# A change to a kernel

A Trainium2 kernel in raw Bass. Each change is traced through the code before it is run; then its result is given, and at the end why.

## The inputs

From the reference program:

~~~python
kernel_name = 'mk_adj_ffn_d1_adj_r2_494dba'
_drawn_inputs = setup_inputs
def setup_inputs(seed: int=0):
    np.random.seed(seed)
    _w = jnp.asarray
    def _rec_inputs():
        import jax
        import jax.numpy as jnp
        _gk = jax.random.key(seed)
        x = -0.0002928 + 1 * jax.random.normal(jax.random.fold_in(_gk, 1), (32, 256, 256), jnp.float32)
        _a = jax.random.bernoulli(jax.random.fold_in(_gk, 2), 0.0625, (32, 256, 256))
        adj = _a.astype(jnp.int32)
        return (x, adj)
    x, adj = _rec_inputs()
    def _L0_gnn_setup():
        import jax, jax.numpy as jnp
        import numpy as np
        NEG_SLOPE = 0.2
        key = jax.random.key(seed)
        k1, k2, k3, k4, k5 = jax.random.split(key, 5)
        B, N, H = (8, 512, 256)
        node_features = jax.random.normal(k1, (B, N, H), dtype=jnp.float32)
        adjacency_matrix = jax.random.randint(k2, (B, N, N), 0, 2, dtype=jnp.int32)
        scale = 1.0 / np.sqrt(2 * H)
        attn_w_src = jax.random.uniform(k3, (H,), jnp.float32, -scale, scale)
        attn_w_dst = jax.random.uniform(k4, (H,), jnp.float32, -scale, scale)
        attn_b = jax.random.uniform(k5, (1,), jnp.float32, -scale, scale)
        return {'node_features': node_features, 'adjacency_matrix': adjacency_matrix, 'attn_w_src': attn_w_src, 'attn_w_dst': attn_w_dst, 'attn_b': attn_b}
    _L0_gnn_all = _L0_gnn_setup()
    _L0_gnn_in = {k: v for k, v in _L0_gnn_all.items() if k in ('attn_w_src', 'attn_w_dst', 'attn_b')}
    del _L0_gnn_all
    def _L0_ffn_setup():
        import jax, jax.numpy as jnp
        import numpy as np
        H = 256
        FF = 4 * H
        E = 8
        K = 2
        B, S = (4, 2048)
        key = jax.random.key(seed)
        ks = jax.random.split(key, 4)
        s = 0.02
        return {'x': jax.random.normal(ks[0], (B, S, H), dtype=jnp.float32), 'Wg': jax.random.normal(ks[1], (H, E), dtype=jnp.float32) * s, 'bg': jnp.zeros((E,), dtype=jnp.float32), 'W1': jax.random.normal(ks[2], (E, H, FF), dtype=jnp.float32) * s, 'b1': jnp.zeros((E, FF), dtype=jnp.float32), 'W2': jax.random.normal(ks[3], (E, FF, H), dtype=jnp.float32) * s, 'b2': jnp.zeros((E, H), dtype=jnp.float32)}
    _L0_ffn_all = _L0_ffn_setup()
    _L0_ffn_in = {k: v for k, v in _L0_ffn_all.items() if k in ('Wg', 'bg', 'W1', 'b1', 'W2', 'b2')}
    del _L0_ffn_all
    return {'x': x, 'adj': adj, 'L0_gnn_attn_w_src': _L0_gnn_in['attn_w_src'], 'L0_gnn_attn_w_dst': _L0_gnn_in['attn_w_dst'], 'L0_gnn_attn_b': _L0_gnn_in['attn_b'], 'L0_ffn_Wg': _L0_ffn_in['Wg'], 'L0_ffn_bg': _L0_ffn_in['bg'], 'L0_ffn_W1': _L0_ffn_in['W1'], 'L0_ffn_b1': _L0_ffn_in['b1'], 'L0_ffn_W2': _L0_ffn_in['W2'], 'L0_ffn_b2': _L0_ffn_in['b2']}
def setup_inputs(seed=0):
    import zlib
    import numpy as np
    out = dict(_drawn_inputs(seed))
    spreads = {'L0_ffn_bg': (0.0, 0.1), 'L0_ffn_b1': (0.0, 0.35), 'L0_ffn_b2': (0.0, 0.1)}
    factors = {}
    for name, (base, spread) in spreads.items():
        noise = np.random.default_rng([zlib.crc32(name.encode()), seed]).standard_normal(out[name].shape)
        drawn = base * np.exp(spread * noise) if base else spread * noise
        out[name] = jnp.asarray(drawn.astype(out[name].dtype))
    for name, factor in factors.items():
        out[name] = (out[name] * factor).astype(out[name].dtype)
    return out
~~~

## The kernel

This version passes the check below. Parts that the changes do not touch are left out, as marked.

~~~python
from contextlib import ExitStack
import concourse.bass as bass
from concourse import mybir
F32 = mybir.dt.float32
F16 = mybir.dt.float16
BF16 = mybir.dt.bfloat16
I32 = mybir.dt.int32
ALU = mybir.AluOpType
ACT = mybir.ActivationFunctionType
AX = mybir.AxisListType
P = 128
GRAPHS = 32
N = 256
H = 256
E = 8
FF = 1024
RB = N // P
KT = H // P
FT = FF // P
TOKENS = GRAPHS * N
TRASH = P
TILE = 256
SUB = TILE // P
TILES = (2 * TOKENS) // TILE + E - 1
REGION = TOKENS + TILE
NULL_BASE = E * REGION
WORDS = H + 4
EPS = 1e-5
SLOPE = 0.2
BIG = 1e30
WSCALE = 256.0
U = 8
BATCH = 4
COLS = BATCH * RB
HALF = KT * FF
STAGES = 45
class At:
    def __init__(self, unit, m, o):
        self.unit, self.m, self.o = unit, m, o
        self.i = unit * m + o
    def back(self, n):
        return At(self.unit, self.m, self.o - n)
    def slot(self, n):
        return self.o % n
    def turn(self, n):
        return (self.unit // n) * self.m + self.o // n
    def within(self, n):
        return not isinstance(self.i, int) or 0 <= self.i < n
    def past(self, n):
        return not isinstance(self.i, int) or self.i >= n
def capped(value, n):
    return min(value, n) if isinstance(value, int) else value
def build_gat_moe(nc, x, adj, w_src, w_dst, attn_b, w_gate, b_gate, w1, b1, w2, b2, out):
    rows = nc.dram_tensor("expert_rows", [NULL_BASE + TILE, WORDS], F32, kind="Internal").ap()
# ... lines 55 to 60 left out
    with ctx:
        def sb(name, shape, dt):
            return ctx.enter_context(nc.sbuf_tensor(name, shape, dt))[tuple(slice(0, n) for n in shape)]
        def sem(name):
            return ctx.enter_context(nc.semaphore(name))
        ctx.enter_context(nc.allow_non_contiguous_dma(reason="a few small vectors"))
        ctx.enter_context(nc.allow_low_precision(reason="places are whole numbers below 2^24"))
        W = sb("W", [P, E * 4 * HALF], F16)
# ... lines 69 to 88 left out
        rowbuf = row_region[:, :].rearrange("p (c w) -> p c w", w=WORDS)
# ... lines 90 to 109 left out
        before = sb("before", [P, P], BF16)
        minus_eye = sb("minus_eye", [P, RB, N], F32)
        rank = sb("rank", [P, COLS, E], F32)
# ... lines 113 to 133 left out
        ad = [sb(f"ad{i}", [P, RB, 2], F32) for i in range(2)]
        rmax = sb("rmax", [P, RB], F32)
        rz = sb("rz", [P, RB], F32)
        rm = sb("rm", [P, RB], F32)
        ebias = [sb(f"ebias{i}", [P, 2, RB], F32) for i in range(2)]
        rinv = sb("rinv", [P, RB], F32)
        lg = sb("lg", [P, COLS, E], F32)
        lg2 = sb("lg2", [P, COLS, E], F32)
        hit = sb("hit", [P, COLS, E], F32)
        first = sb("first", [P, COLS, E], F32)
        second = sb("second", [P, COLS, E], F32)
        top1 = sb("top1", [P, COLS], F32)
        top2 = sb("top2", [P, COLS], F32)
        rank1 = sb("rank1", [P, COLS], F32)
        rank2 = sb("rank2", [P, COLS], F32)
        sel = sb("sel", [P, COLS, E], BF16)
        gate_e = sb("gate_e", [P, COLS], F32)
        gate_w1 = sb("gate_w1", [P, COLS], F32)
        slot_f = sb("slot_f", [P, COLS, E], F32)
        slot_s = sb("slot_s", [P, COLS, E], F32)
        slot_1 = sb("slot_1", [P, 2 * COLS], I32)
        slot_2 = sb("slot_2", [P, 2 * COLS], I32)
        free_at = sb("free_at", [P, E], F32)
# ... lines 157 to 161 left out
        past = e1_both[:, 0:TILES * (E + 1)].rearrange("p (t e) -> p t e", e=E + 1)
# ... lines 163 to 168 left out
        bank = [ctx.enter_context(nc.psum_tensor(f"bank{i}", [P, 512], F32)) for i in range(4)]
        o_ps = ctx.enter_context(nc.psum_tensor("o_ps", [P, RB, 512], F32))
        bank += [None, None] + [ctx.enter_context(nc.psum_tensor(f"bank{i}", [P, 512], F32)) for i in (6, 7)]
        nfT_ps = bank[0][:, :].rearrange("p (k n) -> p k n", k=KT)
        s_ps = bank[1][:, :].rearrange("p (r n) -> p r n", r=RB)
        probsT_ps = bank[2][:, :].rearrange("p (j n) -> p j n", j=RB)
        xnT_ps = bank[6][:, :].rearrange("p (k n) -> p k n", k=KT)
        small = bank[7]
        ad_ps = small[:, 0:RB * 2].rearrange("p (r a) -> p r a", r=RB)
        lg_ps = bank[3][:, 0:RB * E].rearrange("p (r e) -> p r e", r=RB)
        pre_ps = bank[3][:, 64:64 + COLS * E].rearrange("p (c e) -> p c e", c=COLS)
        tot_ps = bank[3][:, 128:128 + E]
        b1T_ps = small[:, 256:256 + E * FT]
# ... lines 182 to 205 left out
        ad_copied = sem("ad_copied")
        diag_ready = sem("diag_ready")
        mask_ready = sem("mask_ready")
        scores_ready = sem("scores_ready")
        rowmax_steps = sem("rowmax_steps")
        exp_ready = sem("exp_ready")
# ... lines 212 to 220 left out
        logits_copied = sem("logits_copied")
        choose_steps = sem("choose_steps")
        prefix_ready = sem("prefix_ready")
        gate_exp = sem("gate_exp")
        rows_free = sem("rows_free")
        place_steps = sem("place_steps")
# ... lines 227 to 245 left out
        def settle(eng, who):
            eng.sem_inc(passed[who], 1)
        CONSTS = 23
        CHOOSE = 13
        PLACE = 12
        PLAN = 18
        def ticks(eng, tick):
            for k in range(2 * U):
                tick(At(U, k // U, k % U))
            with eng.Fori(2, GRAPHS // U) as m:
                for k in range(U):
                    tick(At(U, m, k))
            for k in range(GRAPHS, STAGES):
                tick(At(U, k // U, k % U))
        SPLIT_STEPS = 2 * ((E - 2 + 1) // 2) + 1
        TURNS = (TILES - SPLIT_STEPS) // 2 - 1
# ... lines 262 to 270 left out
        def w_at(e, part):
            return (e * 4 + part) * HALF
# ... lines 273 to 314 left out
            def tick(k):
                store_x2(k.back(9))
                if not (isinstance(k.i, int) and k.i == 1):
                    load_adj(k.back(1))
                if not (isinstance(k.i, int) and k.i == 0):
                    load_x(k)
                if isinstance(k.i, int) and k.i == U - 1:
                    load_w(0)
                    load_w(1)
                    sp.wait_ge(vconst_done, 1)
                    sp.dma_start(out[TOKENS:TOKENS + TRASH, :], template[:, 0, 0:H]).then_inc(trash_zeroed, 16)
                if isinstance(k.i, int) and k.i == GRAPHS + 2:
                    sp.wait_ge(const_steps, CONSTS)
                    sp.dma_start(rows[NULL_BASE:NULL_BASE + TILE, :].rearrange("(s p) w -> p s w", p=P),
                                 template[:, :, :]).then_inc(padded, 16)
# ... lines 330 to 358 left out
        def _(pool):
            done = [0]
            def const(ins):
                done[0] += 1
                ins.then_inc(const_steps, 1)
                pool.wait_ge(const_steps, done[0])
# ... lines 365 to 399 left out
            def root1(g):
                if g.within(GRAPHS):
                    pool.wait_ge(stats1_steps, 4 * (g.i + 1))
                    if g.past(1):
                        pool.wait_ge(root1_steps, 2 * g.i)
                    settle(pool, "pool")
                    nc.gpsimd.tensor_tensor(var1[:, :], mv1[g.slot(2)][:, :, 1], eps[:, :], ALU.add)\
                        .then_inc(root1_steps, 1)
                    pool.wait_ge(root1_steps, 2 * g.i + 1)
                    if g.past(2):
                        pool.wait_ge(nf_ready, 2 * (g.i - 1))
                    settle(pool, "pool")
                    nc.gpsimd.tensor_tensor(rstd1[g.slot(2)][:, :], var1[:, :], minus_half[:, :], ALU.pow)\
                        .then_inc(root1_steps, 1)
# ... lines 414 to 427 left out
            def scatter(g):
                if g.within(GRAPHS):
                    pool.wait_ge(xn_ready, 2 * (g.i + 1))
                    pool.wait_ge(place_steps, PLACE * (g.turn(BATCH) + 1))
                    settle(pool, "pool")
                    for r in range(RB):
                        c = RB * g.slot(8) + r
                        for places in (slot_1, slot_2):
                            nc.gpsimd.indirect_dma_start(rows, bass.IndirectOffsetOnAxis(ap=places[:, c:c + 1], axis=0),
                                                         rowbuf[:, c, :], None).then_inc(scatter_done[g.slot(8)], 16)
            def free(g):
                if g.within(GRAPHS):
                    pool.wait_ge(scatter_done[g.slot(8)], 64 * (g.turn(8) + 1))
                    pool.sem_inc(rows_free, 1)
            def tick(k):
                scatter(k.back(13))
                root1(k)
                root2(k.back(5))
                free(k.back(13))
            pool.sem_inc(rows_free, 8)
            ticks(pool, tick)
            for i, s in enumerate(x2_stored):
# ... lines 450 to 470 left out
        def _(sc):
            nc_act = nc.scalar.activation
            def exps(g):
                if g.within(GRAPHS):
                    sc.wait_ge(rowmax_steps, 5 * (g.i + 1))
                    if g.past(2):
                        sc.wait_ge(probs_turned, g.i - 1)
                    for r in range(RB):
                        nc_act(e1[g.slot(2)][:, r, :], s_ps[:, r, :], ACT.Exp,
                               bias=ebias[g.slot(2)][:, 0, r:r + 1]).then_inc(exp_ready, 1)
                        nc_act(e2[g.slot(2)][:, r, :], s_ps[:, r, :], ACT.Exp,
                               bias=ebias[g.slot(2)][:, 1, r:r + 1], scale=SLOPE).then_inc(exp_ready, 1)
            def normalise(g):
                if g.within(GRAPHS):
                    sc.wait_ge(shift1_ready, g.i + 1)
                    if g.past(4):
                        sc.wait_ge(attn_ready, g.i - 3)
                    p = g.slot(2)
                    for r in range(RB):
                        nc_act(nf[g.slot(4)][:, r, 0:H], xb[g.slot(8)][:, r, :], ACT.Identity,
                               bias=shift1[p][:, r:r + 1], scale=rstd1[p][:, r:r + 1]).then_inc(nf_ready, 1)
            def copy_nfT(g):
                if g.within(GRAPHS):
                    sc.wait_ge(nfT_ready, g.i + 1)
                    if g.past(2):
                        sc.wait_ge(ad_ready, g.i - 1)
                    nc_act(nfT[g.slot(2)], nfT_ps, ACT.Copy).then_inc(nfT_copied, 1)
            def copy_probsT(g):
                if g.within(GRAPHS):
                    sc.wait_ge(probs_turned, g.i + 1)
                    if g.past(2):
                        sc.wait_ge(attn_ready, g.i - 1)
                    nc_act(probsT[g.slot(2)], probsT_ps, ACT.Copy).then_inc(probsT_ready, 1)
            def normalise2(g):
                if g.within(GRAPHS):
                    sc.wait_ge(shift2_ready, g.i + 1)
                    sc.wait_ge(rows_free, g.i + 1)
                    p = g.slot(2)
                    for r in range(RB):
                        nc_act(rowbuf[:, RB * g.slot(8) + r, 0:H], x2[g.slot(4)][:, r, :], ACT.Identity,
                               bias=shift2[p][:, r:r + 1], scale=rstd2[p][:, r:r + 1]).then_inc(xn_ready, 1)
            def copy_xnT(g):
                if g.within(GRAPHS):
                    sc.wait_ge(xnT_ready, g.i + 1)
                    if g.past(2):
                        sc.wait_ge(logits_ready, g.i - 1)
                    nc_act(xnT[g.slot(2)], xnT_ps, ACT.Copy).then_inc(xnT_copied, 1)
            def gate(b):
                sc.wait_ge(choose_steps, CHOOSE * (b + 1))
                nc_act(gate_e[:, :], gate_e[:, :], ACT.Exp).then_inc(gate_exp, 1)
            def split_hi(q):
                sc.wait_ge(w_in[q % 2], 16 * (q // 2 + 1))
# ... lines 523 to 526 left out
                a = w_at(q // 2, 2 * (q % 2))
                nc_act(W[:, a:a + HALF], stage[q % 2][:, :], ACT.Copy, scale=WSCALE).then_inc(w_hi, 1)
            def tick(k):
                normalise2(k.back(6))
                normalise(k.back(1))
                exps(k.back(3))
                copy_probsT(k.back(4))
                copy_nfT(k.back(1))
                copy_xnT(k.back(6))
                b = k.back(11)
                if k.o % BATCH == 3 and b.within(GRAPHS):
                    gate(b.turn(BATCH))
            sc.wait_ge(const_steps, 3)
            nc_act(gate_e[:, 0:1], ones[:, 0:1], ACT.Exp).then_inc(passed["act"], 1)
            sc.wait_ge(passed["act"], 1)
            ticks(sc, tick)
# ... lines 543 to 584 left out
        def _(dve):
# ... lines 586 to 595 left out
            def stats1(g):
                if g.within(GRAPHS):
                    dve.wait_ge(x_in[g.slot(8)], 16 * (g.turn(8) + 1))
                    if g.past(1):
                        dve.wait_ge(stats1_steps, 4 * g.i)
                    for r in range(RB):
                        v.bn_stats(stat1[:, r, :], xb[g.slot(8)][:, r, :]).then_inc(stats1_steps, 1)
                    dve.wait_ge(stats1_steps, 4 * g.i + 2)
                    if g.past(2):
                        dve.wait_ge(shift1_ready, g.i - 1)
                    settle(dve, "dve")
                    for r in range(RB):
                        v.bn_aggr(mv1[g.slot(2)][:, r, :], stat1[:, r, :]).then_inc(stats1_steps, 1)
            def stats2(g):
                if g.within(GRAPHS):
                    dve.wait_ge(x2_steps, 3 * (g.i + 1))
                    if g.past(1):
                        dve.wait_ge(stats2_steps, 4 * g.i)
                    for r in range(RB):
                        v.bn_stats(stat2[:, r, :], x2[g.slot(4)][:, r, :]).then_inc(stats2_steps, 1)
                    dve.wait_ge(stats2_steps, 4 * g.i + 2)
                    if g.past(2):
                        dve.wait_ge(shift2_ready, g.i - 1)
                    settle(dve, "dve")
                    for r in range(RB):
                        v.bn_aggr(mv2[g.slot(2)][:, r, :], stat2[:, r, :]).then_inc(stats2_steps, 1)
            def shifts1(g):
                if g.within(GRAPHS):
                    dve.wait_ge(root1_steps, 2 * (g.i + 1))
                    if g.past(2):
                        dve.wait_ge(nf_ready, 2 * (g.i - 1))
                    p = g.slot(2)
                    v.scalar_tensor_tensor(out=shift1[p][:, :], in0=mv1[p][:, :, 0], scalar=-1.0, in1=rstd1[p][:, :],
                                           op0=ALU.mult, op1=ALU.mult).then_inc(shift1_ready, 1)
            def shifts2(g):
                if g.within(GRAPHS):
                    dve.wait_ge(root2_steps, 2 * (g.i + 1))
                    if g.past(2):
                        dve.wait_ge(xn_ready, 2 * (g.i - 1))
                    p = g.slot(2)
                    v.scalar_tensor_tensor(out=shift2[p][:, :], in0=mv2[p][:, :, 0], scalar=-1.0, in1=rstd2[p][:, :],
                                           op0=ALU.mult, op1=ALU.mult).then_inc(shift2_ready, 1)
            def mask(g):
                if g.within(GRAPHS):
                    dve.wait_ge(adj_in[g.slot(4)], 16 * (g.turn(4) + 1))
                    if g.past(2):
                        dve.wait_ge(scores_ready, g.i - 1)
                    v.tensor_tensor(noedge[g.slot(2)], adjb[g.slot(4)], minus_eye[:, :, :], ALU.is_equal)\
                        .then_inc(mask_ready, 1)
            def copy_ad(g):
                if g.within(GRAPHS):
                    dve.wait_ge(ad_ready, g.i + 1)
                    v.tensor_tensor(ad[g.slot(2)][:, :, :], ad_ps, ad_bias[:, :, :], ALU.add).then_inc(ad_copied, 1)
            def spread(g):
                if g.within(GRAPHS):
                    dve.wait_ge(ad_copied, g.i + 1)
                    if g.past(2):
                        dve.wait_ge(scores_ready, g.i - 1)
                    v.tensor_tensor(diag[g.slot(2)], ident[:, :].unsqueeze(1).to_broadcast((P, RB, P)),
                                    ad[g.slot(2)][:, :, 1:2].to_broadcast((P, RB, P)), ALU.mult)\
                        .then_inc(diag_ready, 1)
            def row_max(g):
                if not g.within(GRAPHS):
                    return
                n = [0]
                def link(ins):
                    n[0] += 1
                    ins.then_inc(rowmax_steps, 1)
                    dve.wait_ge(rowmax_steps, 5 * g.i + n[0])
                a = ad[g.slot(2)][:, :, 0]
                dve.wait_ge(ad_copied, g.i + 1)
                dve.wait_ge(scores_ready, g.i + 1)
                link(v.tensor_reduce(rmax[:, :], s_ps, AX.X, ALU.max))
                link(v.tensor_tensor(rz[:, :], rmax[:, :], a, ALU.add))
                link(v.scalar_tensor_tensor(out=rm[:, :], in0=rz[:, :], scalar=SLOPE, in1=rz[:, :],
                                            op0=ALU.mult, op1=ALU.max))
                if g.past(2):
                    dve.wait_ge(exp_ready, 4 * (g.i - 1))
                link(v.tensor_tensor(ebias[g.slot(2)][:, 0, :], a, rm[:, :], ALU.subtract))
                link(v.scalar_tensor_tensor(out=ebias[g.slot(2)][:, 1, :], in0=a, scalar=SLOPE, in1=rm[:, :],
                                            op0=ALU.mult, op1=ALU.subtract))
            def join(g):
                if g.within(GRAPHS):
                    dve.wait_ge(exp_ready, 4 * (g.i + 1))
                    p = g.slot(2)
                    v.tensor_tensor(e1[p], e1[p], e2[p], ALU.max).then_inc(probs_ready, 1)
            def residual(g):
                if g.within(GRAPHS):
                    dve.wait_ge(attn_ready, g.i + 1)
                    if g.past(1):
                        dve.wait_ge(x2_steps, 3 * g.i)
                    v.reciprocal(rinv[:, :], o_ps[:, :, H]).then_inc(x2_steps, 1)
                    dve.wait_ge(x2_steps, 3 * g.i + 1)
                    if g.past(4):
                        dve.wait_ge(x2_stored[g.slot(4)], 16 * g.turn(4))
                    if g.past(4):
                        dve.wait_ge(xn_ready, 2 * (g.i - 3))
                    for r in range(RB):
                        v.scalar_tensor_tensor(out=x2[g.slot(4)][:, r, :], in0=o_ps[:, r, 0:H], scalar=rinv[:, r:r + 1],
                                               in1=xb[g.slot(8)][:, r, :], op0=ALU.mult, op1=ALU.add)\
                            .then_inc(x2_steps, 1)
            def copy_logits(g):
                if g.within(GRAPHS):
                    dve.wait_ge(logits_ready, g.i + 1)
                    c = RB * g.slot(BATCH)
                    v.tensor_tensor(lg[:, c:c + RB, :], lg_ps, bg_sb[:, :, :], ALU.add).then_inc(logits_copied, 1)
            def over_experts(a):
                return a.unsqueeze(2).to_broadcast((P, COLS, E))
            def choose(b):
                n = [0]
                def link(ins):
                    n[0] += 1
                    ins.then_inc(choose_steps, 1)
                    dve.wait_ge(choose_steps, CHOOSE * b + n[0])
                dve.wait_ge(logits_copied, BATCH * (b + 1))
                link(v.tensor_reduce(top1[:, :], lg[:, :, :], AX.X, ALU.max))
                link(v.tensor_tensor(hit[:, :, :], lg[:, :, :], over_experts(top1[:, :]), ALU.is_equal))
                link(v.tensor_tensor(hit[:, :, :], hit[:, :, :], rank[:, :, :], ALU.mult))
                link(v.tensor_reduce(rank1[:, :], hit[:, :, :], AX.X, ALU.max))
                link(v.tensor_tensor(first[:, :, :], rank[:, :, :], over_experts(rank1[:, :]), ALU.is_equal))
                link(v.scalar_tensor_tensor(out=lg2[:, :, :].rearrange("p c e -> p (c e)"),
                                            in0=first[:, :, :].rearrange("p c e -> p (c e)"), scalar=-BIG,
                                            in1=lg[:, :, :].rearrange("p c e -> p (c e)"),
                                            op0=ALU.mult, op1=ALU.add))
                link(v.tensor_reduce(top2[:, :], lg2[:, :, :], AX.X, ALU.max))
                link(v.tensor_tensor(hit[:, :, :], lg2[:, :, :], over_experts(top2[:, :]), ALU.is_equal))
                link(v.tensor_tensor(hit[:, :, :], hit[:, :, :], rank[:, :, :], ALU.mult))
                link(v.tensor_reduce(rank2[:, :], hit[:, :, :], AX.X, ALU.max))
                link(v.tensor_tensor(second[:, :, :], rank[:, :, :], over_experts(rank2[:, :]), ALU.is_equal))
                link(v.tensor_tensor(sel[:, :, :], first[:, :, :], second[:, :, :], ALU.add))
                link(v.tensor_tensor(gate_e[:, :], top2[:, :], top1[:, :], ALU.subtract))
                assert n[0] == CHOOSE, n
            def place(b, half):
                n = [0]
                def link(ins):
                    n[0] += 1
                    ins.then_inc(place_steps, 1)
                    dve.wait_ge(place_steps, PLACE * b + n[0])
                mine = slice(half * COLS, (half + 1) * COLS)
                dve.wait_ge(gate_exp, b + 1)
                dve.wait_ge(prefix_ready, b + 1)
                link(v.tensor_tensor(slot_f[:, :, :], pre_ps, free_at[:, :].unsqueeze(1).to_broadcast((P, COLS, E)),
                                     ALU.add))
                link(v.tensor_tensor(free_at[:, :], tot_ps, free_at[:, :], ALU.add))
                link(v.tensor_tensor(slot_s[:, :, :], slot_f[:, :, :], first[:, :, :], ALU.mult))
                link(v.tensor_reduce(slot_1[:, mine], slot_s[:, :, :], AX.X, ALU.add))
                link(v.tensor_tensor(slot_s[:, :, :], slot_f[:, :, :], second[:, :, :], ALU.mult))
                link(v.tensor_reduce(slot_2[:, mine], slot_s[:, :, :], AX.X, ALU.add))
                link(v.tensor_copy(rowbuf[:, mine, H + 3], rank1[:, :]))
                link(v.tensor_scalar(gate_w1[:, :], gate_e[:, :], 1.0, None, ALU.add))
                link(v.reciprocal(gate_w1[:, :], gate_w1[:, :]))
                link(v.tensor_tensor(rowbuf[:, mine, H + 1], gate_e[:, :], gate_w1[:, :], ALU.mult))
                link(v.tensor_tensor(rowbuf[:, mine, H + 2], gate_w1[:, :], rowbuf[:, mine, H + 1], ALU.subtract))
                link(v.tensor_scalar(rowbuf[:, mine, H].bitcast(I32), rowbuf[:, mine, H].bitcast(I32),
                                     2 * BATCH * N, None, ALU.add))
                assert n[0] == PLACE, n
            def tick(k):
                shifts2(k.back(6))
                shifts1(k.back(1))
                row_max(k.back(3))
                copy_ad(k.back(2))
                spread(k.back(2))
                b = k.back(12)
                if k.o % BATCH == 0 and b.within(GRAPHS):
                    place(b.turn(BATCH), (b.o // BATCH) % 2)
                copy_logits(k.back(7))
                residual(k.back(5))
                stats2(k.back(5))
                stats1(k)
                mask(k.back(1))
                join(k.back(3))
                b = k.back(10)
                if k.o % BATCH == 2 and b.within(GRAPHS):
                    choose(b.turn(BATCH))
            ticks(dve, tick)
            n = [0]
            def link(ins):
                n[0] += 1
                ins.then_inc(plan_steps, 1)
                dve.wait_ge(plan_steps, n[0])
            def over_tiles(a, width):
                return a.unsqueeze(1).to_broadcast((P, TILES, width))
# ... lines 778 to 858 left out
        def _(pe):
# ... lines 860 to 863 left out
            def turn_nf(g):
                if g.within(GRAPHS):
                    pe.wait_ge(nf_ready, 2 * (g.i + 1))
                    if g.past(1):
                        pe.wait_ge(nfT_copied, g.i)
                    for r in range(RB):
                        for k in range(KT):
                            ins = tp(nfT_ps[:, k, r * P:(r + 1) * P], nf[g.slot(4)][:, r, k * P:(k + 1) * P],
                                     ident[:, :])
                    ins.then_inc(nfT_ready, 1)
            def attend(g):
                if g.within(GRAPHS):
                    pe.wait_ge(probsT_ready, g.i + 1)
                    if g.past(1):
                        pe.wait_ge(x2_steps, 3 * g.i)
                    for r in range(RB):
                        for j in range(RB):
                            ins = mm(o_ps[:, r, 0:H + 1], probsT[g.slot(2)][:, j, r * P:(r + 1) * P],
                                     nf[g.slot(4)][:, j, 0:H + 1], start=(j == 0), stop=(j == RB - 1))
                    ins.then_inc(attn_ready, 1)
            def node_scores(g):
                if g.within(GRAPHS):
                    pe.wait_ge(nfT_copied, g.i + 1)
                    if g.past(1):
                        pe.wait_ge(ad_copied, g.i)
                    for r in range(RB):
                        for k in range(KT):
                            ins = mm(ad_ps[:, r, :], nfT[g.slot(2)][:, k, r * P:(r + 1) * P], w_sd[:, k, :],
                                     start=(k == 0), stop=(k == KT - 1))
                    ins.then_inc(ad_ready, 1)
            def edge_scores(g):
                if g.within(GRAPHS):
                    pe.wait_ge(diag_ready, g.i + 1)
                    pe.wait_ge(mask_ready, g.i + 1)
                    if g.past(1):
                        pe.wait_ge(exp_ready, 4 * g.i)
                    for j in range(RB):
                        mm(s_ps[:, :, j * P:(j + 1) * P], ones[:, :],
                           diag[g.slot(2)][:, j, :].unsqueeze(1).to_broadcast((P, RB, P)), start=(j == 0), stop=False)
                    mm(s_ps, minus_big[:, :], noedge[g.slot(2)], start=False, stop=True).then_inc(scores_ready, 1)
            def turn_probs(g):
                if g.within(GRAPHS):
                    pe.wait_ge(probs_ready, g.i + 1)
                    if g.past(1):
                        pe.wait_ge(probsT_ready, g.i)
                    for r in range(RB):
                        for j in range(RB):
                            ins = tp(probsT_ps[:, j, r * P:(r + 1) * P], e1[g.slot(2)][:, r, j * P:(j + 1) * P],
                                     ident[:, :])
                    ins.then_inc(probs_turned, 1)
            def turn_xn(g):
                if g.within(GRAPHS):
                    pe.wait_ge(xn_ready, 2 * (g.i + 1))
                    if g.past(1):
                        pe.wait_ge(xnT_copied, g.i)
                    for r in range(RB):
                        for k in range(KT):
                            ins = tp(xnT_ps[:, k, r * P:(r + 1) * P],
                                     rowbuf[:, RB * g.slot(8) + r, k * P:(k + 1) * P], ident[:, :])
                    ins.then_inc(xnT_ready, 1)
            def gate_logits(g):
                if g.within(GRAPHS):
                    pe.wait_ge(xnT_copied, g.i + 1)
                    if g.past(1):
                        pe.wait_ge(logits_copied, g.i)
                    if g.o % BATCH == 1 and g.past(4):
                        pe.wait_ge(place_steps, PLACE * g.turn(BATCH))
                    for r in range(RB):
                        for k in range(KT):
                            ins = mm(lg_ps[:, r, :], xnT[g.slot(2)][:, k, r * P:(r + 1) * P], wg_sb[:, k, :],
                                     start=(k == 0), stop=(k == KT - 1))
                    ins.then_inc(logits_ready, 1)
            def count(b):
                pe.wait_ge(logits_copied, capped(BATCH * b + BATCH + 1, GRAPHS))
                pe.wait_ge(choose_steps, CHOOSE * b + 12)
                mm(pre_ps, before[:, :], sel[:, :, :], start=True, stop=False)
                for c in range(COLS - 1):
                    mm(pre_ps[:, c + 1:COLS, :], ones_bf[:, :],
                       sel[:, c:c + 1, :].to_broadcast((P, COLS - 1 - c, E)), start=False, stop=(c == COLS - 2))
                for c in range(COLS):
                    ins = mm(tot_ps, ones_bf[:, :], sel[:, c, :], start=(c == 0), stop=(c == COLS - 1))
                ins.then_inc(prefix_ready, 1)
            def tick(k):
                attend(k.back(5))
                node_scores(k.back(2))
                gate_logits(k.back(7))
                turn_probs(k.back(4))
                turn_nf(k.back(1))
                turn_xn(k.back(6))
                edge_scores(k.back(2))
                b = k.back(11)
                if k.o % BATCH == 3 and b.within(GRAPHS):
                    count(b.turn(BATCH))
            ticks(pe, tick)
            def turn_x(t):
                if t.within(TILES):
                    pe.wait_ge(xr_in[t.slot(2)], 16 * (t.turn(2) + 1))
                    if t.past(1):
                        pe.wait_ge(xT_lo, t.i)
                    for s in range(SUB):
                        for k in range(KT):
                            ins = tp(xT_ps[:, k, s * P:(s + 1) * P], xr[t.slot(2)][:, s, k * P:(k + 1) * P],
                                     ident[:, :])
                    ins.then_inc(xT_ready, 1)
# ... lines 968 to 1004 left out
            def step(t):
                hidden(t)
                turn_x(t.back(-1))
                result(t.back(1))
            steps(pe, step)
_INS = ["x", "adj", "L0_gnn_attn_w_src", "L0_gnn_attn_w_dst", "L0_gnn_attn_b", "L0_ffn_Wg", "L0_ffn_bg",
        "L0_ffn_W1", "L0_ffn_b1", "L0_ffn_W2", "L0_ffn_b2"]
def kernel(**inputs):
# ... lines 1013 to 1018 left out
    for name in _INS:
        a = _np.ascontiguousarray(inputs[name])
        arrays[f"in_{name}_dram"] = a
        args.append(nc.dram_tensor(f"in_{name}_dram", a.shape, _mybir.dt.from_np(a.dtype), kind="ExternalInput").ap())
    out = nc.dram_tensor("out_0_dram", (TOKENS + TRASH, H), F32, kind="ExternalOutput").ap()
# ... lines 1024 to 1027 left out
~~~

## The check

Each version is built for the chip and then run in the instruction-level simulator with its race detector on. The run must end, and the outputs must be finite and agree with the reference within bounds. A version can fail by a data race, a semaphore race, a deadlock, NaN or inf, wrong values, a read of memory that it has not written, or a refusal by the build. The simulator fills memory that was never written with NaN and refuses most reads of bytes that still belong to an earlier tile.

## Change 1, to the kernel above

~~~diff
--- before.py
+++ after.py
@@ -150,7 +150,7 @@
         gate_e = sb("gate_e", [P, COLS], F32)
         gate_w1 = sb("gate_w1", [P, COLS], F32)
         slot_f = sb("slot_f", [P, COLS, E], F32)
-        slot_s = sb("slot_s", [P, COLS, E], F32)
+        slot_s = [sb(f"slot_s{i}", [P, COLS, E], F32) for i in range(2)]
         slot_1 = sb("slot_1", [P, 2 * COLS], I32)
         slot_2 = sb("slot_2", [P, 2 * COLS], I32)
         free_at = sb("free_at", [P, E], F32)
@@ -175,7 +175,7 @@
         xnT_ps = bank[6][:, :].rearrange("p (k n) -> p k n", k=KT)
         small = bank[7]
         ad_ps = small[:, 0:RB * 2].rearrange("p (r a) -> p r a", r=RB)
-        lg_ps = bank[3][:, 0:RB * E].rearrange("p (r e) -> p r e", r=RB)
+        lg_ps = small[:, 16:16 + RB * E].rearrange("p (r e) -> p r e", r=RB)
         pre_ps = bank[3][:, 64:64 + COLS * E].rearrange("p (c e) -> p c e", c=COLS)
         tot_ps = bank[3][:, 128:128 + E]
         b1T_ps = small[:, 256:256 + E * FT]
@@ -436,14 +436,14 @@
                             nc.gpsimd.indirect_dma_start(rows, bass.IndirectOffsetOnAxis(ap=places[:, c:c + 1], axis=0),
                                                          rowbuf[:, c, :], None).then_inc(scatter_done[g.slot(8)], 16)
             def free(g):
-                if g.within(GRAPHS):
+                if g.within(GRAPHS - 8):
                     pool.wait_ge(scatter_done[g.slot(8)], 64 * (g.turn(8) + 1))
                     pool.sem_inc(rows_free, 1)
             def tick(k):
+                free(k.back(14))
                 scatter(k.back(13))
                 root1(k)
                 root2(k.back(5))
-                free(k.back(13))
             pool.sem_inc(rows_free, 8)
             ticks(pool, tick)
             for i, s in enumerate(x2_stored):
@@ -527,15 +527,15 @@
                 a = w_at(q // 2, 2 * (q % 2))
                 nc_act(W[:, a:a + HALF], stage[q % 2][:, :], ACT.Copy, scale=WSCALE).then_inc(w_hi, 1)
             def tick(k):
+                exps(k.back(3))
                 normalise2(k.back(6))
                 normalise(k.back(1))
-                exps(k.back(3))
+                b = k.back(12)
+                if k.o % BATCH == 0 and b.within(GRAPHS):
+                    gate(b.turn(BATCH))
                 copy_probsT(k.back(4))
                 copy_nfT(k.back(1))
                 copy_xnT(k.back(6))
-                b = k.back(11)
-                if k.o % BATCH == 3 and b.within(GRAPHS):
-                    gate(b.turn(BATCH))
             sc.wait_ge(const_steps, 3)
             nc_act(gate_e[:, 0:1], ones[:, 0:1], ACT.Exp).then_inc(passed["act"], 1)
             sc.wait_ge(passed["act"], 1)
@@ -600,6 +600,7 @@
                         dve.wait_ge(stats1_steps, 4 * g.i)
                     for r in range(RB):
                         v.bn_stats(stat1[:, r, :], xb[g.slot(8)][:, r, :]).then_inc(stats1_steps, 1)
+                    yield
                     dve.wait_ge(stats1_steps, 4 * g.i + 2)
                     if g.past(2):
                         dve.wait_ge(shift1_ready, g.i - 1)
@@ -613,6 +614,7 @@
                         dve.wait_ge(stats2_steps, 4 * g.i)
                     for r in range(RB):
                         v.bn_stats(stat2[:, r, :], x2[g.slot(4)][:, r, :]).then_inc(stats2_steps, 1)
+                    yield
                     dve.wait_ge(stats2_steps, 4 * g.i + 2)
                     if g.past(2):
                         dve.wait_ge(shift2_ready, g.i - 1)
@@ -655,25 +657,27 @@
                                     ad[g.slot(2)][:, :, 1:2].to_broadcast((P, RB, P)), ALU.mult)\
                         .then_inc(diag_ready, 1)
             def row_max(g):
-                if not g.within(GRAPHS):
-                    return
-                n = [0]
-                def link(ins):
-                    n[0] += 1
-                    ins.then_inc(rowmax_steps, 1)
-                    dve.wait_ge(rowmax_steps, 5 * g.i + n[0])
-                a = ad[g.slot(2)][:, :, 0]
-                dve.wait_ge(ad_copied, g.i + 1)
-                dve.wait_ge(scores_ready, g.i + 1)
-                link(v.tensor_reduce(rmax[:, :], s_ps, AX.X, ALU.max))
-                link(v.tensor_tensor(rz[:, :], rmax[:, :], a, ALU.add))
-                link(v.scalar_tensor_tensor(out=rm[:, :], in0=rz[:, :], scalar=SLOPE, in1=rz[:, :],
-                                            op0=ALU.mult, op1=ALU.max))
-                if g.past(2):
-                    dve.wait_ge(exp_ready, 4 * (g.i - 1))
-                link(v.tensor_tensor(ebias[g.slot(2)][:, 0, :], a, rm[:, :], ALU.subtract))
-                link(v.scalar_tensor_tensor(out=ebias[g.slot(2)][:, 1, :], in0=a, scalar=SLOPE, in1=rm[:, :],
-                                            op0=ALU.mult, op1=ALU.subtract))
+                if g.within(GRAPHS):
+                    a = ad[g.slot(2)][:, :, 0]
+                    done = 5 * g.i
+                    dve.wait_ge(ad_copied, g.i + 1)
+                    dve.wait_ge(scores_ready, g.i + 1)
+                    v.tensor_reduce(rmax[:, :], s_ps, AX.X, ALU.max).then_inc(rowmax_steps, 1)
+                    yield
+                    dve.wait_ge(rowmax_steps, done + 1)
+                    v.tensor_tensor(rz[:, :], rmax[:, :], a, ALU.add).then_inc(rowmax_steps, 1)
+                    yield
+                    dve.wait_ge(rowmax_steps, done + 2)
+                    v.scalar_tensor_tensor(out=rm[:, :], in0=rz[:, :], scalar=SLOPE, in1=rz[:, :],
+                                           op0=ALU.mult, op1=ALU.max).then_inc(rowmax_steps, 1)
+                    yield
+                    dve.wait_ge(rowmax_steps, done + 3)
+                    if g.past(2):
+                        dve.wait_ge(exp_ready, 4 * (g.i - 1))
+                    v.tensor_tensor(ebias[g.slot(2)][:, 0, :], a, rm[:, :], ALU.subtract)\
+                        .then_inc(rowmax_steps, 1)
+                    v.scalar_tensor_tensor(out=ebias[g.slot(2)][:, 1, :], in0=a, scalar=SLOPE, in1=rm[:, :],
+                                           op0=ALU.mult, op1=ALU.subtract).then_inc(rowmax_steps, 1)
             def join(g):
                 if g.within(GRAPHS):
                     dve.wait_ge(exp_ready, 4 * (g.i + 1))
@@ -685,10 +689,10 @@
                     if g.past(1):
                         dve.wait_ge(x2_steps, 3 * g.i)
                     v.reciprocal(rinv[:, :], o_ps[:, :, H]).then_inc(x2_steps, 1)
+                    yield
                     dve.wait_ge(x2_steps, 3 * g.i + 1)
                     if g.past(4):
                         dve.wait_ge(x2_stored[g.slot(4)], 16 * g.turn(4))
-                    if g.past(4):
                         dve.wait_ge(xn_ready, 2 * (g.i - 3))
                     for r in range(RB):
                         v.scalar_tensor_tensor(out=x2[g.slot(4)][:, r, :], in0=o_ps[:, r, 0:H], scalar=rinv[:, r:r + 1],
@@ -702,71 +706,120 @@
             def over_experts(a):
                 return a.unsqueeze(2).to_broadcast((P, COLS, E))
             def choose(b):
-                n = [0]
-                def link(ins):
-                    n[0] += 1
-                    ins.then_inc(choose_steps, 1)
-                    dve.wait_ge(choose_steps, CHOOSE * b + n[0])
+                flat = lambda t: t[:, :, :].rearrange("p c e -> p (c e)")
+                done = CHOOSE * b
                 dve.wait_ge(logits_copied, BATCH * (b + 1))
-                link(v.tensor_reduce(top1[:, :], lg[:, :, :], AX.X, ALU.max))
-                link(v.tensor_tensor(hit[:, :, :], lg[:, :, :], over_experts(top1[:, :]), ALU.is_equal))
-                link(v.tensor_tensor(hit[:, :, :], hit[:, :, :], rank[:, :, :], ALU.mult))
-                link(v.tensor_reduce(rank1[:, :], hit[:, :, :], AX.X, ALU.max))
-                link(v.tensor_tensor(first[:, :, :], rank[:, :, :], over_experts(rank1[:, :]), ALU.is_equal))
-                link(v.scalar_tensor_tensor(out=lg2[:, :, :].rearrange("p c e -> p (c e)"),
-                                            in0=first[:, :, :].rearrange("p c e -> p (c e)"), scalar=-BIG,
-                                            in1=lg[:, :, :].rearrange("p c e -> p (c e)"),
-                                            op0=ALU.mult, op1=ALU.add))
-                link(v.tensor_reduce(top2[:, :], lg2[:, :, :], AX.X, ALU.max))
-                link(v.tensor_tensor(hit[:, :, :], lg2[:, :, :], over_experts(top2[:, :]), ALU.is_equal))
-                link(v.tensor_tensor(hit[:, :, :], hit[:, :, :], rank[:, :, :], ALU.mult))
-                link(v.tensor_reduce(rank2[:, :], hit[:, :, :], AX.X, ALU.max))
-                link(v.tensor_tensor(second[:, :, :], rank[:, :, :], over_experts(rank2[:, :]), ALU.is_equal))
-                link(v.tensor_tensor(sel[:, :, :], first[:, :, :], second[:, :, :], ALU.add))
-                link(v.tensor_tensor(gate_e[:, :], top2[:, :], top1[:, :], ALU.subtract))
-                assert n[0] == CHOOSE, n
+                v.tensor_reduce(top1[:, :], lg[:, :, :], AX.X, ALU.max).then_inc(choose_steps, 1)
+                yield
+                dve.wait_ge(choose_steps, done + 1)
+                v.tensor_tensor(hit[:, :, :], lg[:, :, :], over_experts(top1[:, :]), ALU.is_equal)\
+                    .then_inc(choose_steps, 1)
+                yield
+                dve.wait_ge(choose_steps, done + 2)
+                v.tensor_tensor(hit[:, :, :], hit[:, :, :], rank[:, :, :], ALU.mult).then_inc(choose_steps, 1)
+                yield
+                dve.wait_ge(choose_steps, done + 3)
+                v.tensor_reduce(rank1[:, :], hit[:, :, :], AX.X, ALU.max).then_inc(choose_steps, 1)
+                yield
+                dve.wait_ge(choose_steps, done + 4)
+                v.tensor_tensor(first[:, :, :], rank[:, :, :], over_experts(rank1[:, :]), ALU.is_equal)\
+                    .then_inc(choose_steps, 1)
+                yield
+                dve.wait_ge(choose_steps, done + 5)
+                v.scalar_tensor_tensor(out=flat(lg2), in0=flat(first), scalar=-BIG, in1=flat(lg),
+                                       op0=ALU.mult, op1=ALU.add).then_inc(choose_steps, 1)
+                yield
+                dve.wait_ge(choose_steps, done + 6)
+                v.tensor_reduce(top2[:, :], lg2[:, :, :], AX.X, ALU.max).then_inc(choose_steps, 1)
+                yield
+                dve.wait_ge(choose_steps, done + 7)
+                v.tensor_tensor(hit[:, :, :], lg2[:, :, :], over_experts(top2[:, :]), ALU.is_equal)\
+                    .then_inc(choose_steps, 1)
+                yield
+                dve.wait_ge(choose_steps, done + 8)
+                v.tensor_tensor(hit[:, :, :], hit[:, :, :], rank[:, :, :], ALU.mult).then_inc(choose_steps, 1)
+                yield
+                dve.wait_ge(choose_steps, done + 9)
+                v.tensor_reduce(rank2[:, :], hit[:, :, :], AX.X, ALU.max).then_inc(choose_steps, 1)
+                yield
+                dve.wait_ge(choose_steps, done + 10)
+                v.tensor_tensor(second[:, :, :], rank[:, :, :], over_experts(rank2[:, :]), ALU.is_equal)\
+                    .then_inc(choose_steps, 1)
+                v.tensor_tensor(gate_e[:, :], top2[:, :], top1[:, :], ALU.subtract).then_inc(choose_steps, 1)
+                yield
+                dve.wait_ge(choose_steps, done + 12)
+                v.tensor_tensor(sel[:, :, :], first[:, :, :], second[:, :, :], ALU.add).then_inc(choose_steps, 1)
             def place(b, half):
-                n = [0]
-                def link(ins):
-                    n[0] += 1
-                    ins.then_inc(place_steps, 1)
-                    dve.wait_ge(place_steps, PLACE * b + n[0])
                 mine = slice(half * COLS, (half + 1) * COLS)
+                done = PLACE * b
+                def after(n):
+                    dve.wait_ge(place_steps, done + n)
+                dve.wait_ge(prefix_ready, b + 1)
+                dve.wait_ge(choose_steps, CHOOSE * (b + 1))
+                v.tensor_tensor(slot_f[:, :, :], pre_ps, free_at[:, :].unsqueeze(1).to_broadcast((P, COLS, E)),
+                                ALU.add).then_inc(place_steps, 1)
                 dve.wait_ge(gate_exp, b + 1)
-                dve.wait_ge(prefix_ready, b + 1)
-                link(v.tensor_tensor(slot_f[:, :, :], pre_ps, free_at[:, :].unsqueeze(1).to_broadcast((P, COLS, E)),
-                                     ALU.add))
-                link(v.tensor_tensor(free_at[:, :], tot_ps, free_at[:, :], ALU.add))
-                link(v.tensor_tensor(slot_s[:, :, :], slot_f[:, :, :], first[:, :, :], ALU.mult))
-                link(v.tensor_reduce(slot_1[:, mine], slot_s[:, :, :], AX.X, ALU.add))
-                link(v.tensor_tensor(slot_s[:, :, :], slot_f[:, :, :], second[:, :, :], ALU.mult))
-                link(v.tensor_reduce(slot_2[:, mine], slot_s[:, :, :], AX.X, ALU.add))
-                link(v.tensor_copy(rowbuf[:, mine, H + 3], rank1[:, :]))
-                link(v.tensor_scalar(gate_w1[:, :], gate_e[:, :], 1.0, None, ALU.add))
-                link(v.reciprocal(gate_w1[:, :], gate_w1[:, :]))
-                link(v.tensor_tensor(rowbuf[:, mine, H + 1], gate_e[:, :], gate_w1[:, :], ALU.mult))
-                link(v.tensor_tensor(rowbuf[:, mine, H + 2], gate_w1[:, :], rowbuf[:, mine, H + 1], ALU.subtract))
-                link(v.tensor_scalar(rowbuf[:, mine, H].bitcast(I32), rowbuf[:, mine, H].bitcast(I32),
-                                     2 * BATCH * N, None, ALU.add))
-                assert n[0] == PLACE, n
+                v.tensor_scalar(gate_w1[:, :], gate_e[:, :], 1.0, None, ALU.add).then_inc(place_steps, 1)
+                after(1)
+                v.tensor_tensor(slot_s[0][:, :, :], slot_f[:, :, :], first[:, :, :], ALU.mult)\
+                    .then_inc(place_steps, 1)
+                v.tensor_tensor(slot_s[1][:, :, :], slot_f[:, :, :], second[:, :, :], ALU.mult)\
+                    .then_inc(place_steps, 1)
+                after(2)
+                v.reciprocal(gate_w1[:, :], gate_w1[:, :]).then_inc(place_steps, 1)
+                after(4)
+                v.tensor_reduce(slot_1[:, mine], slot_s[0][:, :, :], AX.X, ALU.add).then_inc(place_steps, 1)
+                v.tensor_reduce(slot_2[:, mine], slot_s[1][:, :, :], AX.X, ALU.add).then_inc(place_steps, 1)
+                after(5)
+                v.tensor_tensor(rowbuf[:, mine, H + 1], gate_e[:, :], gate_w1[:, :], ALU.mult)\
+                    .then_inc(place_steps, 1)
+                v.tensor_tensor(free_at[:, :], tot_ps, free_at[:, :], ALU.add).then_inc(place_steps, 1)
+                v.tensor_copy(rowbuf[:, mine, H + 3], rank1[:, :]).then_inc(place_steps, 1)
+                v.tensor_scalar(rowbuf[:, mine, H].bitcast(I32), rowbuf[:, mine, H].bitcast(I32),
+                                2 * BATCH * N, None, ALU.add).then_inc(place_steps, 1)
+                after(8)
+                v.tensor_tensor(rowbuf[:, mine, H + 2], gate_w1[:, :], rowbuf[:, mine, H + 1], ALU.subtract)\
+                    .then_inc(place_steps, 1)
+                after(PLACE)
+            def go_on(steps):
+                next(steps, None)
             def tick(k):
+                b = k.back(11)
+                choice = choose(b.turn(BATCH)) if k.o % BATCH == 3 and b.within(GRAPHS) else iter(())
+                peak, first_norm = row_max(k.back(3)), stats1(k)
+                second_norm, sum_up_x2 = stats2(k.back(5)), residual(k.back(5))
+                copy_logits(k.back(8))
+                go_on(peak)
+                go_on(choice)
+                go_on(first_norm)
+                go_on(choice)
+                go_on(peak)
                 shifts2(k.back(6))
                 shifts1(k.back(1))
-                row_max(k.back(3))
+                go_on(peak)
+                go_on(choice)
+                go_on(first_norm)
+                go_on(peak)
+                go_on(choice)
                 copy_ad(k.back(2))
+                go_on(sum_up_x2)
+                go_on(choice)
                 spread(k.back(2))
+                go_on(choice)
+                go_on(sum_up_x2)
+                go_on(choice)
+                mask(k.back(1))
+                go_on(choice)
+                go_on(second_norm)
+                go_on(choice)
+                join(k.back(3))
+                go_on(choice)
+                go_on(second_norm)
+                for _ in choice:
+                    pass
                 b = k.back(12)
                 if k.o % BATCH == 0 and b.within(GRAPHS):
                     place(b.turn(BATCH), (b.o // BATCH) % 2)
-                copy_logits(k.back(7))
-                residual(k.back(5))
-                stats2(k.back(5))
-                stats1(k)
-                mask(k.back(1))
-                join(k.back(3))
-                b = k.back(10)
-                if k.o % BATCH == 2 and b.within(GRAPHS):
-                    choose(b.turn(BATCH))
             ticks(dve, tick)
             n = [0]
             def link(ins):
@@ -886,6 +939,8 @@
                     pe.wait_ge(nfT_copied, g.i + 1)
                     if g.past(1):
                         pe.wait_ge(ad_copied, g.i)
+                    if g.past(6):
+                        pe.wait_ge(logits_copied, g.i - 5)
                     for r in range(RB):
                         for k in range(KT):
                             ins = mm(ad_ps[:, r, :], nfT[g.slot(2)][:, k, r * P:(r + 1) * P], w_sd[:, k, :],
@@ -924,17 +979,15 @@
             def gate_logits(g):
                 if g.within(GRAPHS):
                     pe.wait_ge(xnT_copied, g.i + 1)
+                    pe.wait_ge(ad_copied, capped(g.i + 6, GRAPHS))
                     if g.past(1):
                         pe.wait_ge(logits_copied, g.i)
-                    if g.o % BATCH == 1 and g.past(4):
-                        pe.wait_ge(place_steps, PLACE * g.turn(BATCH))
                     for r in range(RB):
                         for k in range(KT):
                             ins = mm(lg_ps[:, r, :], xnT[g.slot(2)][:, k, r * P:(r + 1) * P], wg_sb[:, k, :],
                                      start=(k == 0), stop=(k == KT - 1))
                     ins.then_inc(logits_ready, 1)
             def count(b):
-                pe.wait_ge(logits_copied, capped(BATCH * b + BATCH + 1, GRAPHS))
                 pe.wait_ge(choose_steps, CHOOSE * b + 12)
                 mm(pre_ps, before[:, :], sel[:, :, :], start=True, stop=False)
                 for c in range(COLS - 1):
@@ -946,14 +999,14 @@
             def tick(k):
                 attend(k.back(5))
                 node_scores(k.back(2))
-                gate_logits(k.back(7))
                 turn_probs(k.back(4))
                 turn_nf(k.back(1))
+                edge_scores(k.back(2))
                 turn_xn(k.back(6))
-                edge_scores(k.back(2))
-                b = k.back(11)
-                if k.o % BATCH == 3 and b.within(GRAPHS):
+                b = k.back(12)
+                if k.o % BATCH == 0 and b.within(GRAPHS):
                     count(b.turn(BATCH))
+                gate_logits(k.back(7))
             ticks(pe, tick)
             def turn_x(t):
                 if t.within(TILES):
~~~

### Trace

1. Hunks, in order:
- `slot_s` becomes two SBUF buffers.
- `lg_ps` moves from bank 3 to `small` (bank 7), columns 16 to 31. `ad_ps` is in columns 0 to 3 of that bank.
- Pool: `free` runs one tick later, first in the tick, and only for graphs 0 to 23 (`rows_free`).
- ACT: `exps` goes first, and `gate` moves from the tick with o%4==3 (back 11) to o%4==0 (back 12).
- DVE: `stats1`, `stats2`, `row_max`, `residual` and `choose` become generators. `choose` swaps its last two results, `place` is reordered with fewer waits, and `tick` interleaves them. `copy_logits` goes to back 8 and `choose` to o%4==3, back 11.
- PE: `node_scores` gains a wait on `logits_copied`, and `gate_logits` gains one on `ad_copied` and loses the one on `place_steps`. `count` loses its `logits_copied` wait and moves to o%4==0, back 12.

2. `slot_s`: the added buffer is COLS*E*4 = 8*8*4 = 256 bytes per partition, which is small. Each half is written in full by a multiply before its reduce. Nothing is open here.

3. Bank 7 now holds `ad_ps` and `lg_ps`. Can PE write one while DVE reads the other? At PE tick k, `node_scores(k-2)` waits `logits_copied >= g.i - 5` = k-7, so `copy_logits(k-8)` is complete, and it is the newest logits group written so far. `gate_logits(k-7)` waits `ad_copied >= g.i + 6` = k-1, so `copy_ad(k-2)` is complete. Tick 8: g=6 waits for 1, and `gate_logits(0)` was issued at tick 7. Last: g=31 waits for min(37,32)=32. PE and DVE alternate on the bank. The groups of each `node_scores` or `gate_logits` call are read out before the next call's first start flag clears the bits.

4. Do those waits close a cycle? DVE tick k begins with `copy_logits(k-8)`, which needs PE tick k-1. `row_max(k-3)` needs `edge_scores(k-3)`, also PE tick k-1. `copy_ad(k-2)` needs `node_scores(k-2)`, which precedes `gate_logits` in PE tick k. Each wait points backwards.

5. `rows_free`: `normalise2(k-6)` needs k-5. The initial 8 plus `free(0..k-14)` at Pool tick k gives 8 + k-13 = k-5. For graph 31, 32 = 8+24, so the cut to `GRAPHS - 8` is exact. `free(k-14)` waits for scatters issued one tick earlier. No hang.

6. Generators: `row_max` has four segments and gets four `go_on(peak)`. `stats1`, `stats2` and `residual` have two each and get two. `choose` is drained by `for _ in choose`. Counts per graph stay 5, 4, 4 and 3. `stats2` starts after both halves of `residual`, with its wait on `3 * (g.i + 1)`. `join(k-3)` comes after the fourth segment of `row_max`, which releases `exps(k-3)`. All segments are issued.

7. `place`, in order of issue: 1 `slot_f`, 2 `gate_w1`, 3 and 4 `slot_s`, 5 reciprocal, 6 and 7 reduces, 8 word H+1, 9 `free_at`, 10 and 11 row words, 12 word H+2. That is 12, equal to PLACE. `after(1)` covers `slot_f`, `after(2)` covers `gate_w1`, `after(4)` both products, `after(5)` the reciprocal, `after(8)` word H+1. The Trainium skill, on PSUM, describes the VectorE queue as strict FIFO, so a count on one engine's increments names a position. `free_at` is rewritten at 9, after `slot_f` was waited for. `gate_exp` is waited for before 2. Closed by `after(PLACE)`.

8. `gate` at ACT tick 12 waits `CHOOSE * (b + 1)` = 13 and changes `gate_e`; `place` reads it after `gate_exp`. The next `gate_e` write is in `choose(1)` at tick 15, after `place(0)` at tick 12. Ordered.

9. `choose`, in order of issue: 1 `top1`, 2 and 3 `hit`, 4 `rank1`, 5 `first`, 6 `lg2`, 7 `top2`, 8 and 9 `hit`, 10 `rank2`, 11 `second`, 12 `gate_e`, and, after `dve.wait_ge(choose_steps, done + 12)`, 13 `sel`. Total 13, as CHOOSE. Before the change `sel` was the 12th and `gate_e` the 13th.

10. Who reads `sel`? `count` on PE, behind `pe.wait_ge(choose_steps, CHOOSE * b + 12)`, which the diff leaves as it was. This threshold now means `second` and `gate_e` are done; `sel` is only then released. Does another wait on PE cover the write of `sel`?

11. First trip: `choose(0)` runs at DVE tick 11 and `count(0)` at PE tick 12. Before it in that tick, `edge_scores(10)` waits `diag_ready >= 11`, set by `spread(10)` at DVE tick 12, behind `sel` on the FIFO queue. So batch 0 is covered indirectly. The same holds for a middle trip: batch 3 is chosen at tick 23 and counted at 24, where `edge_scores(22)` waits for `spread(22)` of DVE tick 24.

12. Batch 6: chosen at tick 35, counted at 36. `edge_scores(34)` is outside GRAPHS, but `turn_xn(30)` waits `xn_ready >= 62`. ACT supplies that after `shift2_ready >= 31`, from `shifts2(30)` at DVE tick 36, again behind `sel`. Covered.

13. Last trip, batch 7: chosen at tick 39 (back 11 = 28), counted at tick 40 (back 12 = 28). At PE tick 40, `attend(35)`, `node_scores(38)`, `turn_probs(36)`, `turn_nf(39)`, `edge_scores(38)` and `turn_xn(34)` are all outside GRAPHS. At tick 39 `gate_logits(32)` is outside too. PE's last graph work is `gate_logits(31)` at tick 38, whose newest DVE wait is `logits_copied >= 31`, from `copy_logits(30)` at DVE tick 38. The removed line `pe.wait_ge(logits_copied, capped(...))` would give 32, from tick 39 before `choose`, so it would not cover `sel` either.

14. So `count(7)` stands only on `choose_steps >= 13*7+12 = 103`. The DVE instruction that writes `sel` waits for the same 103. Instruction 102 (`second`) and 103 (`gate_e`) finish, then both engines are released at once: DVE writes `sel[:, :, :]`, while PE's `mm(pre_ps, before[:, :], sel[:, :, :], ...)` and the following matmuls read it. Nothing orders the write before the read. PE may take batch 6's choices for the last four graphs.

15. Is the reverse order (an old read against the new write) also open? `place(6)` at tick 36 waited `prefix_ready >= 7`, so earlier reads are over. The one pair is the write and read of `sel` in batch 7.

16. Weighing: bank sharing, `rows_free`, the generators and `place` close on their waits. `place(7)` and `gate` wait for all 104 increments, so no deadlock arises. The unordered pair on `sel` exists on every schedule, and both sides start from one semaphore value. Wrong slots could follow, but the detector is expected to meet the unordered access first. Forecast: a data race on `sel` between VectorE and TensorE at the last `count`.

Verdict before the run: it fails with a data race (chance of passing: 4 in 100).

### Result

The version failed with a data race.

~~~text
RaceCondition: Single-core race (core 0)
READ(sel) without proper synchronization with prior op WRITE(sel) which is DVE instruction #928, but this READ is only synchronized with DVE instructions through #927.
Prior Instruction I-5565 : DVE TensorTensor wait:S[choose_steps]>=103 out=[dt.bfloat16@sel_set:[[64, 128], [1, 64]]] in=[dt.float32@first_set:[[64, 128], [1, 64]], dt.float32@second_set:[[64, 128], [1, 64]]] op=AluOpType.add  update:S[choose_steps]++1
Current Instruction I-7473 :  PE Matmult wait:S[choose_steps]>=103 out=[dt.float32@bank3_set+64:[[512, 128], [1, 64]]] in=[dt.bfloat16@sel_set:[[64, 128], [1, 64]], dt.bfloat16@before_set:[[128, 128], [1, 128]]] start_tensor_calc=True stop_tensor_calc=False tile_size=(128, 128) tile_position=(0, 0) 
~~~

## Trying a fix

Steps 9, 10 and 14 found this. DVE I-5565 writes `sel` as the 13th `choose` result, and PE I-7473 also waits only for 103 = 13*7+12. `count` must wait for all 13 results; that one line keeps the new DVE order.

~~~diff
--- before.py
+++ after.py
@@ -989,5 +989,5 @@
                     ins.then_inc(logits_ready, 1)
             def count(b):
-                pe.wait_ge(choose_steps, CHOOSE * b + 12)
+                pe.wait_ge(choose_steps, CHOOSE * (b + 1))
                 mm(pre_ps, before[:, :], sel[:, :, :], start=True, stop=False)
                 for c in range(COLS - 1):
~~~

`count(7)` now waits for 104, an increment that comes from the write of `sel` itself, and every earlier batch gains the same cover. No cycle follows: `choose(b)` finishes at the tick before `count(b)`, and the next `choose` comes after `place(b)` has waited for `prefix_ready`. No count or buffer changes. What remains is a fault hidden behind this one, likely in the left-out tail, where `rows_free` no longer covers the last eight graphs. Chance of passing: 88 in 100.

The patched version passed the check.

The pass confirms that with 104 `count(7)` is ordered after the write of `sel` and that nothing deadlocks in the simulator; the patched version was not run on a chip. It cures the fault and gives up only the unsafe overlap. Issuing `sel` before `gate_e` would also mend it, at the cost of part of the reordering. The forecast's `rows_free` risk was a guess at left-out lines; the run met no such fault.

## Why change 1 failed

The rule: a wait covers a write only if the increments it counts must include the write's own, or one that comes from work ordered after the write, as in steps 11 and 12. It comes from the code's counts and the message. In the passing kernel `sel` was the 12th link, so `CHOOSE * b + 12` covered it. The Trainium skill says engines synchronise only through semaphores, so a chip could also count with batch 6's choices (not run).

The trace in hindsight. Steps 9, 10, 13 and 14 decided it, and they hold: the threshold stops one increment short of `sel`, and PE tick 40 has no other wait that reaches past it. Steps 11 and 12 correctly explain why batches 0, 3 and 6 do not race: the waits reach `spread(10)`, `spread(22)` and `shifts2(30)`, each issued behind `sel`. The patched version differs from the failing one only in the wait of `count`, so its pass supports, in the simulator, the closures of the bank 7 sharing, `rows_free`, the generators and `place`. The trace named no second fault.

To carry over. When a change reorders instructions that increment one counting semaphore, recount the thresholds of waits on other engines against the instruction they are meant to cover. Test the last batch too, where waits for other work that happened to give the order are gone.
